# A change to a kernel

A Trainium2 kernel in raw Bass. Each change is traced through the code before it is run; then its result is given, and at the end why.

## The inputs

The reference program's inputs, by name, type and shape:

~~~text
L0_attn_hidden_states: float32 [16, 256, 128]
L0_attn_Wq: float32 [128, 128]
L0_attn_bq: float32 [128]
L0_attn_Wk: float32 [128, 128]
L0_attn_bk: float32 [128]
L0_attn_Wv: float32 [128, 128]
L0_attn_bv: float32 [128]
L0_attn_W1: float32 [128, 128]
L0_attn_b1: float32 [128]
L0_attn_W2: float32 [128, 16]
L0_attn_b2: float32 [16]
L0_ffn_router_w: float32 [32, 128]
L0_ffn_router_bias: float32 [32]
L0_ffn_gate_w: float32 [32, 128, 128]
L0_ffn_up_w: float32 [32, 128, 128]
L0_ffn_down_w: float32 [32, 128, 128]
L0_ffn_sgate_w: float32 [512, 128]
L0_ffn_sup_w: float32 [512, 128]
L0_ffn_sdown_w: float32 [128, 512]
L1_attn_ln1_g: float32 [128]
L1_attn_ln1_b: float32 [128]
L1_attn_ln2_g: float32 [128]
L1_attn_ln2_b: float32 [128]
L1_attn_time_decay: float32 [128]
L1_attn_time_first: float32 [128]
L1_attn_time_mix_k: float32 [128]
L1_attn_time_mix_v: float32 [128]
L1_attn_time_mix_r: float32 [128]
L1_attn_att_Wk: float32 [128, 128]
L1_attn_att_Wv: float32 [128, 128]
L1_attn_att_Wr: float32 [128, 128]
L1_attn_att_Wo: float32 [128, 128]
L1_attn_cm_k: float32 [128]
L1_attn_cm_r: float32 [128]
L1_attn_ffn_Wk: float32 [512, 128]
L1_attn_ffn_Wr: float32 [128, 128]
L1_attn_ffn_Wv: float32 [128, 512]
L1_ffn_shared_w1: float32 [512, 128]
L1_ffn_shared_w2: float32 [128, 512]
L1_ffn_experts_w1: float32 [8, 512, 128]
L1_ffn_experts_w2: float32 [8, 128, 512]
L1_ffn_gate_w: float32 [8, 128]
~~~

## The kernel

This version passes the check below. Parts that the changes do not touch are left out, as marked.

~~~python
import itertools
from contextlib import ExitStack
import numpy as np
import concourse.bass as bass
from concourse import mybir
F32 = mybir.dt.float32
F32R = mybir.dt.float32r
BF16 = mybir.dt.bfloat16
I32 = mybir.dt.int32
ALU = mybir.AluOpType
ACT = mybir.ActivationFunctionType
AX = mybir.AxisListType
P = 128
NB, T = 16, 256
TILES = NB * T // P
GROUPS = 8
TPG = TILES // GROUPS
GW = TPG * P
# ... lines 19 to 24 stand in the diff
VC = 2 * HD + 2
# ... lines 26 to 29 left out
ROWS0 = -(-(K0 * TILES // 2 + E0 - 1) // TPG) * GW
ROWS1 = -(-(K1 * TILES // 2 + E1 - 1) // TPG) * GW
# ... lines 32 to 34 left out
LN_EPS = 1e-5
# ... lines 36 to 38 left out
FROM = 1
# ... lines 40 to 42 left out
def at(tile, start, size=P):
    return tile[:, bass.ds(start, size)]
# ... lines 45 to 65 left out
    def __init__(self, eng, sem, base=0):
        self.eng, self.sem, self.base, self.n = eng, sem, base, 0
    def mark(self, ins):
        self.n += 1
        ins.then_inc(self.sem, 1)
    def wait(self):
        self.eng.wait_ge(self.sem, FROM + self.base + self.n)
# ... lines 73 to 75 left out
def build(nc, a, out):
    top = ExitStack()
    with top:
        def keep(name, cols, dt=F32, rows=P):
            return top.enter_context(nc.sbuf_tensor(name, [rows, cols], dt))
        ready, taken, spent = [], [], []
        def ready_semaphores(n):
            engines = (nc.sync, nc.scalar, nc.vector, nc.gpsimd, nc.tensor)
            for i in range(n):
                ready.append(nc.alloc_semaphore(f"ready_{next(serial)}"))
# ... lines 86 to 90 left out
        def plain_semaphore(name):
            return nc.alloc_semaphore(f"{name}_{next(serial)}")
# ... lines 93 to 101 left out
        serial = itertools.count()
# ... lines 103 to 109 stand in the diff
        mean = keep("mean", TILES)
        rstd = keep("rstd", TILES)
        spread = keep("spread", TILES)
        root_tmp = keep("root_tmp", 2 * TILES)
        g_stats, g_mv = keep("g_stats", TPG * 6), keep("g_mv", TPG * 2)
        g_rstd, g_var = (keep(n, TPG) for n in ("g_rstd", "g_var"))
# ... lines 116 to 124 stand in the diff
            c.mark(nc.vector.tensor_tensor(mean_, s[:, :, 1], s[:, :, 4], ALU.add))
# ... lines 126 to 223 left out
            rwkv(nc, a, locals())
# ... lines 225 to 231 stand in the diff
        def sb(name, cols, dt=F32, rows=P):
            return phase.enter_context(nc.sbuf_tensor(name, [rows, cols], dt))
        PR = 2 * HR
# ... lines 235 to 243 left out
        with ExitStack() as s:
            def tb(name, cols, dt=F32, rows=P):
                return s.enter_context(nc.sbuf_tensor(name, [rows, cols], dt))
            sem = lambda n: env["semaphore"](n)
            ps = [s.enter_context(nc.psum_tensor(f"ps{i}", [P, GW], F32)) for i in range(8)]
# ... lines 249 to 251 left out
            w2 = tb("w2", PR)
            b = {n: tb(f"b_{n}", 1) for n in ("bv", "b1")}
# ... lines 254 to 260 stand in the diff
            vstat, vmean = tb("vstat", BPG * 6), tb("vmean", BPG)
# ... lines 262 to 266 left out
            qk_ps, qk_sb, turned_ps, turned_sb = map(sem, ("qk_ps", "qk_sb", "turned_ps", "turned_sb"))
            up_ps = {x: sem(f"up_{x}_ps") for x in "qk"}
            up_sb = {x: sem(f"up_{x}_sb") for x in "qk"}
            pr_ps = {x: sem(f"pr_{x}_ps") for x in "qk"}
            pr_sb = {x: sem(f"pr_{x}_sb") for x in "qk"}
# ... lines 272 to 277 left out
            with nc.Block() as block:
                @block.sync
                def _(sp):
# ... lines 281 to 284 left out
                    for i, n in enumerate("qk"):
                        sp.dma_start(w_qk[:, i * P:(i + 1) * P], a["W" + n]).then_inc(weights, 16)
                        sp.dma_start(b_qk[:, i * P:(i + 1) * P],
                                     a["b" + n].rearrange("c o -> o c").partition_broadcast(P)).then_inc(weights, 16)
                    sp.wait_ge(cleared, FROM + 4)
                    for r in range(2):
                        sp.dma_start(w2[:, r * HR:r * HR + HEADS], a["W2"]).then_inc(weights, 16)
                        sp.dma_start(b2[r * HR:r * HR + HEADS, :], a["b2"]).then_inc(weights, 16)
# ... lines 293 to 299 stand in the diff
                    nc.gpsimd.memset(w2[:, :], 0.0).then_inc(cleared, 1)
# ... lines 301 to 305 left out
                def _(pe):
# ... lines 307 to 335 left out
                    def step(g, u):
                        if not is_at(g, GROUPS):
                            pe.wait_ge(v_sb, FROM + g)
                            nc.tensor.matmul(ps[2][:, :], w["Wv"][:, :], at(h_fm, g * GW, GW),
# ... lines 340 to 346 stand in the diff
                                pe.wait_ge(up_sb[x], FROM + g)
                                pe.wait_ge(pr_sb[x], FROM + g - 1)
                                nc.tensor.matmul(down[x][0:PR, :], w2[:, :], gelu[x][:, :],
# ... lines 350 to 359 left out
                def _(act):
                    for rows, first in ((slice(0, HR), 0), (slice(HR, PR), HR), (slice(PR, P), 0)):
                        nc.scalar.activation(pick[rows, :].rearrange("p (h t) -> p h t", t=P),
# ... lines 363 to 369 stand in the diff
                            act.wait_ge(fm_ps, FROM + g2 * 2 + u + 1)
                            nc.scalar.activation(at(h_fm, g2 * (2 * GW) + u * GW, GW), ps[6 + u][:, :],
                                                 ACT.Copy).then_inc(fm_sb, 1)
# ... lines 373 to 379 stand in the diff
                            ACT.Copy).then_inc(turned_sb, 1)
# ... lines 381 to 488 left out
            def tb(name, cols, dt=F32, rows=P):
                return s.enter_context(nc.sbuf_tensor(name, [rows, cols], dt))
# ... lines 491 to 783 left out
# ... lines 784 to 790 stand in the diff
    pre = f"e{layer}_"
    LW = E + 8
    NP, PT, GPP = 2, TILES // 2, GROUPS // 2
    PE_COLS = PT * E
    JT = -(-(K * PT + E - 1) // TPG) * TPG
    JQ = JT // TPG
# ... lines 797 to 814 stand in the diff
    with ExitStack() as s:
        def tb(name, cols, dt=F32, rows=P):
            return s.enter_context(nc.sbuf_tensor(pre + name, [rows, cols], dt))
        def bank(name, n=1):
            return s.enter_context(nc.psum_tensor(pre + "ps_" + name, [P, n * GW], F32))
        SPLIT = (("sgate0", SH * P), ("sup0", SH * P)) if gated else (("sw1", SH * P),)
        w_hi = {n: tb(n + "_hi", c, F32R) for n, c in SPLIT}
        w_lo = {n: tb(n + "_lo", c, F32R) for n, c in SPLIT}
        w_down = tb("w_down", SH * P)
        w_all = tb("w_all", E * WE)
        router, bias = tb("router", E), tb("bias", E) if gated else None
# ... lines 826 to 829 left out
        ADDED, SCALED, NORMED = (0, 0, 0) if gated else (GPP, 2, 2)
# ... lines 831 to 835 left out
        count, padded, ends, base = (tb(n, E) for n in ("count", "padded", "ends", "base"))
# ... lines 837 to 839 left out
        place8 = tb("place8", TILES * 8)
        rows_of = env["rows_of0"] if gated else tb("rows_of", TILES * K, I32)
        tile_cols = tb("tile_cols", NP * JT, I32, rows=1)
# ... lines 843 to 849 stand in the diff
        h_fm = [tb(f"h_fm{i}", GW) for i in range(OWN)]
        with ExitStack() as lent:
            def early(name, dt=F32):
# ... lines 853 to 859 stand in the diff
            x_hi, x_lo = ([tb(f"{n}{i}", GW, F32R) for i in range(2)] for n in ("x_hi", "x_lo"))
            w_low = tb("w_low", E * CH1 * P, F32R)
            low_cols = tb("low_cols", NP * JT, I32, rows=1)
            up_rounded, up_lo, up_made, x_rest = map(sem, ("up_rounded", "up_lo", "up_made", "x_rest"))
        L = logits[:, :].rearrange("p (t e) -> p t e", e=LW)
        R = left[:, :].rearrange("p (t e) -> p t e", e=LW)
        B = best[:, :].rearrange("p (t e) -> p t e", e=8)
        C = chosen[:, :].rearrange("p (t e) -> p t e", e=8)
        M = mask[:, :].rearrange("p (t e) -> p t e", e=E)
        G = gates[:, :].rearrange("p (t e) -> p t e", e=E)
        PL = places[:, :].rearrange("p (t e) -> p t e", e=E)
        P8 = place8[:, :].rearrange("p (t e) -> p t e", e=8)
# ... lines 872 to 879 left out
        small, big, staged = map(sem, ("small", "big", "staged"))
        hi_made, lo_made, constants = map(sem, ("hi_made", "lo_made", "constants"))
# ... lines 882 to 889 left out
        scattered = [plain(f"scattered{i}") for i in range(GROUPS)]
        loaded = [sem(f"loaded{i}") for i in range(XB)]
        stored = [sem(f"stored{i}") for i in range(YB)]
        gathered = [plain(f"gathered{i}") for i in range(GB)]
        x_ps, x_sb, first_ps, t_silu, t_hidden, h_ps, h_sb, y_ps, y_sb = map(
            sem, ("x_ps", "x_sb", "first_ps", "t_silu", "t_hidden", "h_ps", "h_sb", "y_ps", "y_sb"))
        combined, own = sem("combined"), sem("own")
        c_loaded = sem("c_loaded") if gated else None
        normed, x_ready = sem("normed"), sem("x_ready")
# ... lines 899 to 901 left out
        def bank_x(n):
            return ring[(3 * (n - TURN_X) + 1) % 4] if gated else ps_x[0]
# ... lines 904 to 907 left out
        def tile(x, t):
            return x[:, t * P:(t + 1) * P]
        def group(x, g):
            return x[:, g * GW:(g + 1) * GW]
        with nc.Block() as block:
            @block.sync
            def _(sp):
                sp.dma_start(router[:, :], a["router" if gated else "gate_w1"]).then_inc(small, 16)
# ... lines 916 to 922 stand in the diff
                    sp.dma_start(w_all[:, i * WC:(i + 1) * WC],
                                 a["w0" if gated else "w1"][:, i * WC:(i + 1) * WC]).then_inc(big, 16)
                if gated:
                    for n in RWKV_IN:
                        sp.dma_start(env["c_in"][n][:, :], a[n]).then_inc(c_loaded, 16)
                sp.wait_ge(lo_made, FROM + len(SPLIT))
                def load(n):
                    part, q = divmod(n, JQ)
                    if q == 0:
                        for g in range(part * GPP, (part + 1) * GPP):
# ... lines 933 to 952 stand in the diff
                                     group(x_tok, g).rearrange("p (b u c) -> p b u c", u=TPB, c=P)).then_inc(
                                         x_stats_done, 16)
                    sp.wait_ge(x_stats_done, FROM + 16 * GROUPS)
                else:
                    for i in range(YB):
                        sp.wait_ge(stored[i], FROM + 16 * ((QUADS - 1 - i) // YB + 1))
                    sp.wait_ge(c_loaded, FROM + 16 * len(RWKV_IN))
            @block.gpsimd
            def _(pool):
# ... lines 962 to 966 left out
                nc.gpsimd.memset(flow3[:, :, 1:PT], 1.0).then_inc(constants, 1)
                nc.gpsimd.iota(tile_start[:, 0:1], pattern=[[P * P, 1]], base=0, channel_multiplier=P,
                               allow_small_or_imprecise_dtypes=True).then_inc(constants, 1)
                pool.wait_ge(constants, FROM + 6)
                nc.gpsimd.affine_select(out=later[:, :], in_=later[:, :], compare_op=ALU.is_ge, fill=0.0, base=0,
# ... lines 972 to 1003 stand in the diff
            def _(pe):
                def turn(g):
                    if g >= NORMED:
# ... lines 1007 to 1013 stand in the diff
# ... lines 1014 to 1106 left out
                def turn_x(q):
                    pe.wait_ge(loaded[q % XB], FROM + 16 * (q // XB + 1))
                    if gated:
                        pe.wait_ge(y_sb if q == JQ else h_sb, FROM + (q if q == JQ else max(q - TURN_X - TURN_H, 0)))
# ... lines 1111 to 1118 stand in the diff
                    pe.wait_ge(x_sb, FROM + n + 1)
# ... lines 1120 to 1200 left out
            def combine_slot(n):
# ... lines 1202 to 1208 stand in the diff
                def norm_y(g):
                    act.wait_ge(y_scaled, FROM + 1)
                    for t in range(g * TPG, (g + 1) * TPG):
                        last = nc.scalar.activation(tile(y_tok, t), tile(y_tok, t), ACT.Identity,
                                                    bias=shift_y[:, t:t + 1], scale=scale_y[:, t:t + 1])
                    last.then_inc(y_normed, 1)
                def norm_x(g):
# ... lines 1216 to 1222 stand in the diff
                    act.wait_ge(fm_ps, FROM + g + 1)
                    nc.scalar.activation(h_fm[g][:, :], ps_t[:, :], ACT.Copy).then_inc(fm_sb, 1)
# ... lines 1225 to 1326 left out
                for n in range(0 if gated else QUADS * TPG + TURN_H):
                    if n < QUADS * TPG:
                        silu_out(n)
                    if n >= TURN_H:
# ... lines 1331 to 1336 stand in the diff
                cs, cr = Chain(dve, stats_own), Chain(dve, root_own)
                def add_x(g):
                    dve.wait_ge(y_normed, FROM + g + 1 - ADDED)
                    nc.vector.tensor_tensor(group(x_tok, g), group(x_tok, g), group(y_tok, g), ALU.add).then_inc(x_added, 1)
# ... lines 1341 to 1422 left out
                def place(part):
# ... lines 1424 to 1427 left out
                    c.link(nc.vector.tensor_tensor(PL[:, t0:t1], upto[:, :].rearrange("p (e t) -> p t e", t=PT), rank, ALU.add))
                    c.link(nc.vector.scalar_tensor_tensor(PL[:, t0:t1], PL[:, t0:t1], 1.0, M, ALU.add, ALU.mult))
# ... lines 1430 to 1435 stand in the diff
                    c.link(nc.vector.tensor_reduce(owner[:, :], below[:, :], axis=AX.X, op=ALU.add))
                    c.link(nc.vector.tensor_scalar(owner[:, :], owner[:, :], float(E - 1), float(WE), ALU.min, ALU.mult))
# ... lines 1438 to 1537 left out
                shared_out(GROUPS - 1)
# ... lines 1539 to 1557 stand in the diff
                    g_stats, g_mv, g_rstd = env["g_stats"], env["g_mv"], env["g_rstd"]
                    env["group_stats"](cn, y, g_stats)
                    yield
                    cn.wait()
# ... lines 1562 to 1577 left out
                def advance(steps):
                    while residuals and steps != 0:
                        if next(residuals[0], residuals) is residuals:
                            residuals.pop()
                        elif steps:
                            steps -= 1
# ... lines 1584 to 1589 left out
                def x_rest_out(q):
                    dve.wait_ge(x_sb, FROM + q + 1)
                    dve.wait_ge(first_ps, FROM + max(q - 1, 0) * TPG)
                    nc.vector.tensor_tensor(x_lo[q % 2][:, :], bank_x(q)[:, :], x_hi[q % 2][:, :].bitcast(F32),
                                            ALU.subtract).then_inc(x_rest, 1)
# ... lines 1595 to 1602 stand in the diff
                    x_rest_out(0)
                for n in range(steps):
                    if gated:
                        if n < QUADS:
                            hidden_out(n)
                        advance(6)
                    elif n >= DOWN and (n - DOWN) % TPG == TPG - 1:
                        y_out((n - DOWN) // TPG)
# ... lines 1611 to 1630 stand in the diff
    KINDS = 4
    names = ("k", "v", "r")
    with ExitStack() as s:
        def tb(name, cols, dt=F32, rows=P):
            return s.enter_context(nc.sbuf_tensor("c_" + name, [rows, cols], dt))
# ... lines 1636 to 1641 left out
        sem = lambda n: env["semaphore"]("c_" + n)
# ... lines 1643 to 1648 left out
        rstd, scale1 = roots[:, 0:TILES], roots[:, TILES:2 * TILES]
# ... lines 1650 to 1661 left out
        gate, prod = tb("gate", GW), tb("prod", GW)
        ps_t = [bank(f"t{i}") for i in range(2)]
        ps_kvr = [bank(f"kvr{i}") for i in range(2)]
        ps_f = [bank(f"f{i}") for i in range(2)]
        ps_o, ps_v = bank("o"), bank("v")
        GPP, PT, GB = GROUPS // 2, TILES // 2, 2 * TPG
        rows_of0, weight0 = env["rows_of0"], env["weight0"]
        got = [tb(f"got{i}", K0 * P) for i in range(GB)]
# ... lines 1670 to 1672 left out
        gathered = [env["plain_semaphore"](f"c_gathered{i}") for i in range(GB)]
        combined, tail_own, t_scaled, t_normed = map(sem, ("combined", "tail_own", "t_scaled", "t_normed"))
        shared2, rests_made, weights_made = map(sem, ("shared2", "rests_made", "weights_made"))
        FEEDS = ("cm_k", "cm_r")
        loaded, derived, chain0, scaled1 = map(sem, ("loaded", "derived", "chain0", "scaled1"))
        rows1, h_rows, fm1_ps, xa_ready, kvr_ps, kvr_sb = map(
            sem, ("rows1", "h_rows", "fm1_ps", "xa_ready", "kvr_ps", "kvr_sb"))
        gaps_made, widened, exped, wkv_ready, o_ps, o_sb = map(
            sem, ("gaps_made", "widened", "exped", "wkv_ready", "o_ps", "o_sb"))
# ... lines 1682 to 1691 left out
        def group(x, g):
# ... lines 1693 to 1698 stand in the diff
            @block.sync
            def _(sp):
                for n in ("ffn_Wk", "ffn_Wv"):
                    sp.dma_start(mats[n][:, :], a[n]).then_inc(loaded, 16)
                sp.wait_ge(loaded, FROM + 32)
            @block.vector
            def _(dve):
# ... lines 1706 to 1799 left out
                def output_ratio(g):
                    co.mark(nc.vector.reciprocal(den[:, :], den[:, :]))
                    co.wait()
                    co.link(nc.vector.scalar_tensor_tensor(num[:, :], kvr["r"][g % 2][:, :], 1.0, num[:, :], ALU.add, ALU.mult))
                    nc.vector.scalar_tensor_tensor(wkv[g % 2][:, :], num[:, :], 0.5, den[:, :], ALU.mult,
                                                   ALU.mult).then_inc(wkv_ready, 1)
# ... lines 1806 to 1815 stand in the diff
                    nc.vector.scalar_tensor_tensor(shift2[:, :], g_mv[:, :].rearrange("p (t s) -> p t s", s=2)[:, :, 0], -1.0,
                                                   g_rstd[:, :], ALU.mult, ALU.mult).then_inc(scaled2, 1)
                def product(g):
# ... lines 1819 to 1821 left out
                    nc.vector.scalar_tensor_tensor(prod[:, :], gate[:, :], 1.0, ps_v[:, :], ALU.add,
# ... lines 1823 to 1829 stand in the diff
                    for t in range(TPG):
                        o = (g * TPG + t) * 6
                        nc.vector.bn_stats(stats[:, o:o + 6], tile(y_tok, g, t)).then_inc(stats_done, 1)
# ... lines 1833 to 1923 left out
            def _(act):
                nc.scalar.activation(decay[:, :], vec["time_decay"][:, :], ACT.Exp).then_inc(derived, 1)
                def rows_in(g):
                    act.wait_ge(scaled1, FROM + (1 if g < GPP else (g - GPP) // 2 + 2))
                    for t in range(TPG):
                        last = nc.scalar.activation(tile(y_tok, g, t), tile(x_tok, g, t), ACT.Identity,
# ... lines 1930 to 1936 stand in the diff
                    act.wait_ge(ready, FROM + g + 1)
                    act.wait_ge(used, FROM + len(names_) * g)
                    for n in names_:
                        last = nc.scalar.activation(b3(rest[n][:, :]), b3(src[g % 2][:, :], W1T)[:, :, 0:T], ACT.Identity,
                                                    scale=rest_of[n][:, :])
# ... lines 1942 to 1967 left out
                def exps(g):
# ... lines 1969 to 1975 left out
                    nc.scalar.activation(e[:, :], e[:, :], ACT.Exp, scale=-1.0).then_inc(exped, 1)
# ... lines 1977 to 1983 stand in the diff
                    act.wait_ge(fm2_ps, FROM + g + 1)
                    act.wait_ge(f_mixed, FROM + 2 * max(g - 1, 0))
                    nc.scalar.activation(b3(xc[g % 2][:, :], W1T)[:, :, 1:W1T], b3(ps_t[1][:, :]), ACT.Identity,
                                         bias=vec["ln2_b"][:, :], scale=vec["ln2_g"][:, :]).then_inc(xc_ready, 1)
                def front_norm_y(g):
                    act.wait_ge(front_scaled, FROM + 1)
                    for t in range(TPG):
                        last = nc.scalar.activation(tile(y_tok, g, t), tile(y_tok, g, t), ACT.Identity,
                                                    bias=col(shift_y1, g, t), scale=col(scale_y1, g, t))
                    last.then_inc(front_normed, 1)
# ... lines 1994 to 2000 stand in the diff
# ... lines 2001 to 2121 left out
    gate, up, down = (f("L0_ffn_" + n).transpose(2, 0, 1) for n in ("gate_w", "up_w", "down_w"))
# ... lines 2123 to 2135 left out
    first = f("L1_ffn_experts_w1").transpose(2, 0, 1)
# ... lines 2137 to 2149 left out
~~~

## The check

Each version is built for the chip and then run in the instruction-level simulator with its race detector on. The run must end, and the outputs must be finite and agree with the reference within bounds. A version can fail by a data race, a semaphore race, a deadlock, NaN or inf, wrong values, a read of memory that it has not written, or a refusal by the build. The simulator fills memory that was never written with NaN and refuses most reads of bytes that still belong to an earlier tile.

## Change 1, to the kernel above

~~~diff
--- before.py
+++ after.py
@@ -19,6 +19,8 @@
 BPG = GW // T
 TPB = T // P
 N = TILES * P
+HW = P + 2
+NO_ROW = 2 * N
 HEADS, HD = 16, 8
 HR = 32
 LO, HI = 16, 16
@@ -103,7 +105,11 @@
         ready_semaphores(116)
         x_tok = keep("x_tok", N)
         y_tok = keep("y_tok", N)
-        h_tok = keep("h_tok", N)
+        h_wide = keep("h_wide", TILES * HW)
+        def h_rows(t0, n):
+            return h_wide[:, t0 * HW:(t0 + n) * HW].rearrange("p (t c) -> p t c", c=HW)[:, :, 0:P]
+        def h_row(t):
+            return h_wide[:, t * HW:t * HW + P]
         ident = keep("ident", P)
         ones = keep("ones", P)
         stats = keep("stats", TILES * 6)
@@ -116,9 +122,9 @@
         scale_y1, shift_y1, shift_x1 = (keep(n, TILES) for n in ("scale_y1", "shift_y1", "shift_x1"))
         rows_of0, weight0 = keep("rows_of0", TILES * K0, I32), keep("weight0", K0 * TILES)
         ys0 = nc.dram_tensor("e0_ys1", (ROWS0, P), F32, kind="Internal").ap()
-        zeros = keep("zeros", P)
-        sorted_rows = [[nc.dram_tensor(f"e{layer}_xs{i}", (n, P), F32, kind="Internal").ap() for i in range(2)]
-                       for layer, n in enumerate((ROWS0, ROWS1))]
+        zeros = keep("zeros", HW)
+        sorted_rows = [[nc.dram_tensor(f"e{layer}_xs{i}", (n, wide), F32, kind="Internal").ap() for i in range(2)]
+                       for layer, (n, wide) in enumerate(((ROWS0, P), (ROWS1, HW)))]
         rows_cleared = [nc.alloc_semaphore(f"e{layer}_rows_cleared") for layer in range(2)]
         def merge_stats(c, st, mean_, var_, tmp_, count):
             s = st.rearrange("p (t s) -> p t s", s=6)
@@ -225,7 +231,7 @@
         phase_over()
         routed(nc, a, locals(), 1)
 def attention0(nc, a, env):
-    x_tok, y_tok, h_tok = env["x_tok"], env["y_tok"], env["h_tok"]
+    x_tok, y_tok, h_tok = env["x_tok"], env["y_tok"], env["h_wide"]
     ident, ones = env["ident"], env["ones"]
     phase = ExitStack()
     with phase:
@@ -254,7 +260,7 @@
             b2 = tb("b2", 1, rows=PR)
             h_fm = tb("h_fm", N)
             qk_tok = tb("qk_tok", LO * 2 * P)
-            rows_fm = {"q": h_tok, "k": y_tok}
+            rows_fm = {"q": h_tok[:, 0:N], "k": y_tok[:, :]}
             v_fm, v_cent = tb("v_fm", GW), tb("v_cent", GW)
             gelu = {x: tb(f"gelu_{x}", GW) for x in "qk"}
             part_weight = tb("part_weight", 1)
@@ -293,7 +299,8 @@
                     for rows, done in zip(env["sorted_rows"], env["rows_cleared"]):
                         for x in rows:
                             sp.dma_start(x.rearrange("(p n) c -> p n c", p=P),
-                                         env["zeros"][:, :].unsqueeze(1).broadcast_to([P, x.shape[0] // P, P])).then_inc(
+                                         env["zeros"][:, 0:x.shape[1]].unsqueeze(1).broadcast_to(
+                                             [P, x.shape[0] // P, x.shape[1]])).then_inc(
                                              done, 16)
                 @block.gpsimd
                 def _(pool):
@@ -340,7 +347,7 @@
                                              start=True, stop=True).then_inc(v_ps, 1)
                             for x in "qk":
                                 pe.wait_ge(up_sb[x], FROM + g)
-                                nc.tensor.matmul(up[x][:, :], w["W1"][:, :], at(rows_fm[x], g * GW, GW),
+                                nc.tensor.matmul(up[x][:, :], w["W1"][:, :], rows_fm[x][:, bass.ds(g * GW, GW)],
                                                  start=True, stop=True).then_inc(up_ps[x], 1)
                         if not is_at(g, 0):
                             for x in "qk":
@@ -363,7 +370,7 @@
                                              ident[rows, first:first + HEADS].unsqueeze(2).broadcast_to(
                                                  [rows.stop - rows.start, HEADS, P]), ACT.Copy).then_inc(pick_made, 1)
                     nc.scalar.activation(q_parts[PR:P, :].rearrange("p (t c) -> p t c", c=P),
-                                         env["zeros"][PR:P, :].unsqueeze(1).broadcast_to([P - PR, TILES, P]),
+                                         env["zeros"][PR:P, 0:P].unsqueeze(1).broadcast_to([P - PR, TILES, P]),
                                          ACT.Copy).then_inc(rows_cleared, 1)
                     with act.Fori(0, GROUPS // 2) as g2:
                         for u in range(2):
@@ -373,7 +380,7 @@
                     for n in range(2 * NTURN):
                         half, x, hq = n // NTURN, n % NTURN // (NTURN // 2), n % (NTURN // 2)
                         act.wait_ge(turned_ps, FROM + n + 1)
-                        dst = rows_fm["qk"[x]][:, :].rearrange("p (b h t) -> p h b t", h=HEADS, t=HI)
+                        dst = rows_fm["qk"[x]].rearrange("p (b h t) -> p h b t", h=HEADS, t=HI)
                         nc.scalar.activation(
                             dst[:, hq * TPG:(hq + 1) * TPG, half * NB // 2:(half + 1) * NB // 2, :],
                             ps[2 + n % 2][:, :].rearrange("p (h b t) -> p h b t", h=TPG, t=HI),
@@ -784,7 +791,8 @@
 WE0, WE1 = 3 * P, 2 * CH1 * P
 BIG = float(2 ** 30)
 def routed(nc, a, env, layer):
-    x_tok, y_tok, h_tok, ident = (env[n] for n in ("x_tok", "y_tok", "h_tok", "ident"))
+    x_tok, y_tok, ident = (env[n] for n in ("x_tok", "y_tok", "ident"))
+    h_row = env["h_row"]
     stats, mean, rstd, spread = (env[n] for n in ("stats", "mean", "rstd", "spread"))
     gated = layer == 0
     E, K, SH, WE = ((E0, K0, SH0, WE0), (E1, K1, CH1, WE1))[layer]
@@ -797,18 +805,18 @@
     QUADS = NP * JQ
     ROWS = JT * P
     SU = GROUPS * SH
-    XB, YB, GB, LAG = 4, 4, 4 if gated else 5, 9 if gated else 6
+    XB, YB, GB, LAG = 4, 4, 4, 9
     TURN_X, TURN_H, DOWN = 2, 2, 3 if gated else 4
     BEHIND = 2
     TURN_AT = (9, 12, 15, 18)
     AT_TOTALS, AT_RANKS, AT_OWNERS = (17, 19, 22) if gated else (23, 26, 29)
     xs, cleared = env["sorted_rows"][layer], env["rows_cleared"][layer]
     assert ROWS == (ROWS0, ROWS1)[layer]
-    ys = [nc.dram_tensor(f"{pre}ys{i}", (ROWS, P), F32, kind="Internal").ap() for i in range(1 if gated else NP)]
+    XW = P if gated else HW
     if gated:
-        assert ROWS == ROWS0
-        ys.append(env["ys0"])
-    OVER = NP - 1 if gated else NP
+        ys = [nc.dram_tensor(f"{pre}ys0", (ROWS, P), F32, kind="Internal").ap(), env["ys0"]]
+    else:
+        token_rows = nc.dram_tensor(f"{pre}token_rows", (K * N + ROWS + 2, P), F32, kind="Internal").ap()
     RUNS = ((0, JQ), (JQ, QUADS)) if gated else ((0, QUADS),)
     sem = lambda n: env["semaphore"](pre + n)
     plain = lambda n: env["plain_semaphore"](pre + n)
@@ -843,7 +851,7 @@
         pick, weight = tb("pick", PE_COLS), env["weight0"] if gated else tb("weight", K * TILES)
         HB, TB = 4, 2 if gated else 3
         hidden, h_turned = ([tb(f"{n}{i}", GW) for i in range(k)] for n, k in (("hidden", HB), ("h_turned", TB)))
-        x_rows = [tb(f"x_rows{i}", GW) for i in range(XB)]
+        x_rows = [tb(f"x_rows{i}", TPG * XW) for i in range(XB)]
         w_stage = x_rows[:len(SPLIT)]
         OWN = 4 if gated else GROUPS
         h_hi, h_lo = ([tb(f"{n}{i}", GW, F32R) for i in range(OWN)] for n in ("h_hi", "h_lo"))
@@ -853,7 +861,15 @@
                 return [lent.enter_context(nc.sbuf_tensor(f"{pre}{name}{g}", [P, GW], dt)) for g in range(OWN, GROUPS)]
             h_hi, h_lo, h_fm = h_hi + early("h_hi", F32R), h_lo + early("h_lo", F32R), h_fm + early("h_fm")
         y_rows = [tb(f"y_rows{i}", GW) for i in range(YB)]
-        got = [tb(f"got{i}", K * P) for i in range(GB)]
+        RW = (1 if gated else TPG) * K * P
+        got = [tb(f"got{i}", RW) if gated else env["h_wide"][:, i * RW:(i + 1) * RW] for i in range(GB)]
+        if not gated:
+            place_of, token_row = tb("place_of", JT), tb("token_row", QUADS * TPG, I32)
+            as_second, unused = ([tb(f"{n}{i}", TPG) for i in range(2)] for n in ("as_second", "unused"))
+            p_shift = tb("p_shift", TILES)
+            tags, rows_known, rows_own, p_scaled, p_normed = map(
+                sem, ("tags", "rows_known", "rows_own", "p_scaled", "p_normed"))
+            sent = [plain(f"sent{i}") for i in range(YB)]
         if gated:
             x_turned = [tb(f"x_turned{i}", GW) for i in range(2)]
         else:
@@ -916,7 +932,7 @@
                 if gated:
                     sp.dma_start(bias[:, :], a["router_bias"].partition_broadcast(P)).then_inc(small, 16)
                 for i, (n, c) in enumerate(SPLIT):
-                    sp.dma_start(w_stage[i][:, :], a[n]).then_inc(staged, 16)
+                    sp.dma_start(w_stage[i][:, 0:c], a[n]).then_inc(staged, 16)
                 sp.dma_start(w_down[:, :], a["sdown0" if gated else "sw2"]).then_inc(big, 16)
                 WC = E // 4 * WE
                 for i in range(4):
@@ -933,20 +949,39 @@
                             sp.wait_ge(scattered[g], 16 * TPG * K)
                     if n >= XB:
                         sp.wait_ge(x_ps, FROM + n - XB + 1)
-                    sp.dma_start(x_rows[n % XB][:, :].rearrange("p (t c) -> p t c", c=P),
+                        if not gated:
+                            sp.wait_ge(rows_known, FROM + n - XB + 1)
+                    sp.dma_start(x_rows[n % XB][:, :].rearrange("p (t c) -> p t c", c=XW),
                                  xs[part][q * GW:(q + 1) * GW].rearrange("(t p) c -> p t c", p=P)).then_inc(
                                      loaded[n % XB], 16)
                 def store(m):
                     sp.wait_ge(y_sb, FROM + m + 1)
                     sp.dma_start(ys[m // JQ][m % JQ * GW:(m % JQ + 1) * GW].rearrange("(t p) c -> p t c", p=P),
                                  y_rows[m % YB][:, :].rearrange("p (t c) -> p t c", c=P)).then_inc(stored[m % YB], 16)
-                for first, end in RUNS:
+                def token_order(g):
+                    if g % GPP == 0:
+                        last = (g // GPP + 1) * JQ
+                        for i in range(YB):
+                            sp.wait_ge(sent[i], 16 * TPG * ((last - 1 - i) // YB + 1))
+                    if g >= GB:
+                        sp.wait_ge(combined, FROM + (g - GB + 1) * TPG)
+                    sp.dma_start(got[g % GB][:, :].rearrange("p (t c) -> p t c", t=TPG),
+                                 token_rows[g * K * GW:(g + 1) * K * GW].rearrange("(t p k) c -> p t (k c)", p=P, k=K)
+                                 ).then_inc(gathered[g % GB], 16)
+                for first, end in RUNS if gated else ():
                     for n in range(first, end + LAG):
                         if n < end:
                             load(n)
                         if n - LAG >= first:
                             store(n - LAG)
                 if not gated:
+                    for n in range(QUADS):
+                        load(n)
+                        if n in (JQ + 6, JQ + 7):
+                            for i in range(2):
+                                token_order(2 * (n - JQ - 6) + i)
+                    for g in range(GPP, GROUPS):
+                        token_order(g)
                     for g in range(GROUPS):
                         sp.wait_ge(x_ready, FROM + g + 1)
                         sp.dma_start(env["out"][g * BPG:(g + 1) * BPG].rearrange("b (u p) c -> p b u c", p=P),
@@ -972,32 +1007,46 @@
                                         pattern=[[-1, P]], channel_multiplier=1).then_inc(constants, 1)
                 for i, (n, c) in enumerate(SPLIT):
                     pool.wait_ge(staged, FROM + 16 * len(SPLIT))
-                    nc.gpsimd.tensor_copy(w_hi[n][:, :], w_stage[i][:, :]).then_inc(hi_made, 1)
+                    nc.gpsimd.tensor_copy(w_hi[n][:, :], w_stage[i][:, 0:c]).then_inc(hi_made, 1)
                     pool.wait_ge(hi_made, FROM + i + 1)
-                    nc.gpsimd.tensor_tensor(w_lo[n][:, :], w_stage[i][:, :], w_hi[n][:, :].bitcast(F32),
+                    nc.gpsimd.tensor_tensor(w_lo[n][:, :], w_stage[i][:, 0:c], w_hi[n][:, :].bitcast(F32),
                                             ALU.subtract).then_inc(lo_made, 1)
                 if gated:
                     env["renew_semaphores"](pool)
                 pool.wait_ge(cleared, 16 * NP)
+                if not gated:
+                    nc.gpsimd.iota(env["h_wide"][:, :].rearrange("p (t c) -> p t c", c=HW)[:, :, P:P + 1],
+                                   pattern=[[K * P, TILES]], base=-NO_ROW, channel_multiplier=K,
+                                   allow_small_or_imprecise_dtypes=True).then_inc(tags, 1)
+                    nc.gpsimd.iota(place_of[:, :], pattern=[[P, JT]], base=1, channel_multiplier=1,
+                                   allow_small_or_imprecise_dtypes=True).then_inc(tags, 1)
+                    pool.wait_ge(tags, FROM + 2)
                 for part in range(NP):
                     pool.wait_ge(placed, FROM + part + 1)
                     for t in range(part * PT, (part + 1) * PT):
                         for k in range(K):
                             nc.gpsimd.indirect_dma_start(
                                 out=xs[part], out_offset=bass.IndirectOffsetOnAxis(ap=rows_of[:, t * K + k:t * K + k + 1], axis=0),
-                                in_=tile(h_tok, t), in_offset=None, bounds_check=ROWS - 1).then_inc(scattered[t // TPG], 16)
+                                in_=env["h_wide"][:, t * HW:t * HW + XW], in_offset=None, bounds_check=ROWS - 1).then_inc(scattered[t // TPG], 16)
                         if (t + 1) * K % 8 == 0:
                             pool.wait_ge(scattered[t // TPG], 16 * K * (t % TPG + 1))
-                for part in range(OVER):
-                    last = (part + 1) * JQ
+                for n in range(0 if gated else QUADS * TPG):
+                    q, t = divmod(n, TPG)
+                    if t == 0:
+                        pool.wait_ge(rows_known, FROM + q + 1)
+                        pool.wait_ge(y_sb, FROM + q + 1)
+                    nc.gpsimd.indirect_dma_start(
+                        out=token_rows, out_offset=bass.IndirectOffsetOnAxis(ap=token_row[:, n:n + 1], axis=0),
+                        in_=tile(y_rows[q % YB], t), in_offset=None, bounds_check=K * N + ROWS + 1).then_inc(sent[q % YB], 16)
+                if gated:
                     for i in range(YB):
-                        pool.wait_ge(stored[i], FROM + 16 * ((last - 1 - i) // YB + 1))
-                    for t in range(part * PT, (part + 1) * PT):
+                        pool.wait_ge(stored[i], FROM + 16 * ((JQ - 1 - i) // YB + 1))
+                    for t in range(PT):
                         if t >= GB:
                             pool.wait_ge(combined, FROM + t - GB + 1)
                         for k in range(K):
                             nc.gpsimd.indirect_dma_start(
-                                out=got[t % GB][:, k * P:(k + 1) * P], out_offset=None, in_=ys[part],
+                                out=got[t % GB][:, k * P:(k + 1) * P], out_offset=None, in_=ys[0],
                                 in_offset=bass.IndirectOffsetOnAxis(ap=rows_of[:, t * K + k:t * K + k + 1], axis=0),
                                 bounds_check=ROWS - 1).then_inc(gathered[t % GB], 16)
             @block.tensor
@@ -1007,7 +1056,7 @@
                         pe.wait_ge(h_ready, FROM + g + 1 - NORMED)
                     pe.wait_ge(fm_sb, FROM + g)
                     for t in range(TPG):
-                        last = nc.tensor.transpose(ps_t[:, t * P:(t + 1) * P], tile(h_tok, g * TPG + t), ident[:, :])
+                        last = nc.tensor.transpose(ps_t[:, t * P:(t + 1) * P], h_row(g * TPG + t), ident[:, :])
                     last.then_inc(fm_ps, 1)
                 def route(g):
                     if g == 0:
@@ -1111,8 +1160,7 @@
                     else:
                         pe.wait_ge(x_rest, FROM + q)
                     for t in range(TPG):
-                        o = slice(t * P, (t + 1) * P)
-                        last = nc.tensor.transpose(bank_x(q)[:, o], x_rows[q % XB][:, o], ident[:, :])
+                        last = nc.tensor.transpose(tile(bank_x(q), t), x_rows[q % XB][:, t * XW:t * XW + P], ident[:, :])
                     last.then_inc(x_ps, 1)
                 def gate_up(n):
                     pe.reg_load(cols[n % 4], tile_cols[0:1, n * TPG:(n + 1) * TPG])
@@ -1202,7 +1250,7 @@
                 if gated:
                     trio, i = divmod(n - JQ - 2, 3)
                     return 2 * trio + i if trio >= 0 and i < 2 and 2 * trio + i < PT else None
-                trio, i = divmod(n - JT - 12, 3)
+                trio, i = divmod(n - JT - 14, 3)
                 return 2 * trio + i if trio >= 0 and i < 2 and 2 * trio + i < PT else None
             @block.scalar
             def _(act):
@@ -1216,7 +1264,7 @@
                     if g // 2 >= SCALED:
                         act.wait_ge(x_scaled, FROM + g // 2 + 1 - SCALED)
                     for t in range(g * TPG, (g + 1) * TPG):
-                        last = nc.scalar.activation(tile(h_tok, t), tile(x_tok, t), ACT.Identity,
+                        last = nc.scalar.activation(h_row(t), tile(x_tok, t), ACT.Identity,
                                                     bias=shift_x[:, t:t + 1], scale=rstd[:, t:t + 1])
                     last.then_inc(h_ready, 1)
                 def turned(g):
@@ -1331,6 +1379,12 @@
                         h_out(n - TURN_H)
                     if n % TPG == 1 and n // TPG + 1 < QUADS:
                         x_out(n // TPG + 1)
+                for g in range(0 if gated else GPP, 0 if gated else GROUPS):
+                    act.wait_ge(p_scaled, FROM + (g - GPP) // 2 + 1)
+                    for t in range(g * TPG, (g + 1) * TPG):
+                        last = nc.scalar.activation(tile(y_tok, t), tile(y_tok, t), ACT.Identity,
+                                                    bias=p_shift[:, t:t + 1], scale=rstd[:, t:t + 1])
+                    last.then_inc(p_normed, 1)
             @block.vector
             def _(dve):
                 c = Chain(dve, dve_own)
@@ -1430,6 +1484,9 @@
                     for t in range(t0, t1):
                         c.mark(nc.vector.max(P8[:, t], PL[:, t]))
                     c.wait()
+                    if not gated:
+                        c.mark(nc.vector.tensor_copy(
+                            env["h_wide"][:, :].rearrange("p (t c) -> p t c", c=HW)[:, t0:t1, P + 1:HW], P8[:, t0:t1, 0:1]))
                     c.link(nc.vector.tensor_scalar(rows_of[:, t0 * K:t1 * K].rearrange("p (t k) -> p t k", k=K),
                                                    P8[:, t0:t1, 0:K], -1.0, None, ALU.add))
                     dve.sem_inc(placed, 1)
@@ -1539,19 +1596,50 @@
                 weights = itertools.chain(weigh(0), weigh(1))
                 cc = Chain(dve, own)
                 def combine(t):
-                    dve.wait_ge(gathered[t % GB], 16 * K * (t // GB + 1))
+                    if gated:
+                        dve.wait_ge(gathered[t % GB], 16 * K * (t // GB + 1))
+                        rows = got[t % GB]
+                    else:
+                        g, i = divmod(t, TPG)
+                        dve.wait_ge(gathered[g % GB], 16 * (g // GB + 1))
+                        rows = got[g % GB][:, i * K * P:(i + 1) * K * P]
                     y = tile(y_tok, t)
                     for k in range(K):
-                        ins = nc.vector.scalar_tensor_tensor(y, got[t % GB][:, k * P:(k + 1) * P],
+                        ins = nc.vector.scalar_tensor_tensor(y, rows[:, k * P:(k + 1) * P],
                                                              weight[:, k * TILES + t:k * TILES + t + 1], y,
                                                              ALU.mult, ALU.add)
                         if k < K - 1:
                             cc.link(ins)
                     ins.then_inc(combined, 1)
-                    if t % TPG == TPG - 1:
+                    if t < PT and t % TPG == TPG - 1:
                         advance(None)
                         residuals.append(residual(t // TPG))
+                    if t >= PT and t % (2 * TPG) == 2 * TPG - 1:
+                        advance(None)
+                        residuals.append(pair_residual(t // (2 * TPG)))
                 cn, residuals = Chain(dve, normed), []
+                def pair_residual(pair):
+                    t0, t1 = 2 * pair * TPG, 2 * (pair + 1) * TPG
+                    cols = slice(t0, t1)
+                    dve.wait_ge(combined, FROM + t1)
+                    for t in range(t0, t1):
+                        cn.mark(nc.vector.bn_stats(stats[:, t * 6:t * 6 + 6], tile(y_tok, t)))
+                        if t % 2:
+                            yield
+                    cn.wait()
+                    yield from env["merge_steps"](cn, stats[:, t0 * 6:t1 * 6], mean[:, cols], rstd[:, cols], spread[:, cols],
+                                                  P // 2)
+                    cn.mark(nc.vector.tensor_scalar(spread[:, cols], rstd[:, cols], 1.0 / P, LN_EPS, ALU.mult, ALU.add))
+                    yield
+                    cn.wait()
+                    yield from env["inverse_root_steps"](cn, rstd[:, cols], spread[:, cols], env["root_tmp"][:, cols])
+                    nc.vector.scalar_tensor_tensor(p_shift[:, cols], mean[:, cols], -1.0, rstd[:, cols], ALU.mult,
+                                                   ALU.mult).then_inc(p_scaled, 1)
+                    yield
+                    for g in range(2 * pair, 2 * pair + 2):
+                        dve.wait_ge(p_normed, FROM + g - GPP + 1)
+                        nc.vector.tensor_tensor(group(x_tok, g), group(x_tok, g), group(y_tok, g), ALU.add).then_inc(x_ready, 1)
+                        yield
                 def residual(g):
                     y = group(y_tok, g)
                     dve.wait_ge(combined, FROM + (g + 1) * TPG)
@@ -1595,8 +1683,23 @@
                 def y_out(q):
                     dve.wait_ge(y_ps, FROM + (q + 1) * TPG)
                     if q >= YB:
-                        dve.wait_ge(stored[q % YB], FROM + 16 * (q // YB))
+                        dve.wait_ge(sent[q % YB], 16 * TPG * (q // YB))
                     nc.vector.tensor_copy(y_rows[q % YB][:, :], bank_y(q)[:, :]).then_inc(y_sb, 1)
+                def rows_to_tokens(q):
+                    if q == 0:
+                        dve.wait_ge(tags, FROM + 2)
+                    dve.wait_ge(loaded[q % XB], FROM + 16 * (q // XB + 1))
+                    tag = x_rows[q % XB][:, :].rearrange("p (t c) -> p t c", c=XW)
+                    places_ = place_of[:, q % JQ * TPG:(q % JQ + 1) * TPG]
+                    second_, unused_ = as_second[q % 2][:, :], unused[q % 2][:, :]
+                    nc.vector.tensor_tensor(second_, tag[:, :, P + 1], places_, ALU.not_equal)
+                    nc.vector.scalar_tensor_tensor(unused_, tag[:, :, P + 1], 0.0, places_, ALU.is_equal,
+                                                   ALU.mult).then_inc(rows_own, 1)
+                    dve.wait_ge(rows_own, FROM + 2 * q + 1)
+                    nc.vector.tensor_tensor(second_, second_, unused_, ALU.add).then_inc(rows_own, 1)
+                    dve.wait_ge(rows_own, FROM + 2 * q + 2)
+                    nc.vector.scalar_tensor_tensor(token_row[:, q * TPG:(q + 1) * TPG], tag[:, :, P], float(NO_ROW),
+                                                   second_, ALU.add, ALU.add).then_inc(rows_known, 1)
                 dve.wait_ge(sum_out, FROM + GROUPS)
                 steps = QUADS + DOWN if gated else QUADS * TPG + DOWN
                 if not gated:
@@ -1611,20 +1714,23 @@
                     if not gated:
                         if n % TPG == 2 and n // TPG + 1 < QUADS:
                             x_rest_out(n // TPG + 1)
+                        if n % TPG == 0 and n // TPG < QUADS:
+                            rows_to_tokens(n // TPG)
                         advance(4)
                     if n % (1 if gated else 4) == 0:
                         next(weights, None)
                     if combine_slot(n) is not None:
                         combine(combine_slot(n))
-                late = [t for t in range(OVER * PT) if t not in map(combine_slot, range(steps))]
+                late = [t for t in range(PT if gated else TILES) if t not in map(combine_slot, range(steps))]
                 for t in late:
                     combine(t)
-                    advance(None)
+                    advance(None if gated else 2)
                 advance(None)
                 if gated:
                     dve.wait_ge(x_stats_done, FROM + PT)
 def rwkv(nc, a, env):
-    x_tok, y_tok, h_tok, ident = env["x_tok"], env["y_tok"], env["h_tok"], env["ident"]
+    x_tok, y_tok, ident = env["x_tok"], env["y_tok"], env["ident"]
+    h_row = env["h_row"]
     stats, mean, spread, root_tmp = (env[n] for n in ("stats", "mean", "spread", "root_tmp"))
     g_stats, g_mv, g_rstd, g_var = (env[n] for n in ("g_stats", "g_mv", "g_rstd", "g_var"))
     W1T = T + 1
@@ -1693,6 +1799,10 @@
             return x[:, g * GW:(g + 1) * GW]
         def tile(x, g, t):
             return x[:, (g * TPG + t) * P:(g * TPG + t + 1) * P]
+        def t3(x):
+            return x.rearrange("p (t c) -> p t c", c=P)
+        def h_group(g):
+            return env["h_rows"](g * TPG, TPG)
         def col(x, g, t):
             return x[:, g * TPG + t:g * TPG + t + 1]
         with nc.Block() as block:
@@ -1806,10 +1916,11 @@
                 def attended(g):
                     dve.wait_ge(o_ps, FROM + g + 1)
                     dve.wait_ge(h_rows, FROM + g + 1)
-                    nc.vector.tensor_tensor(group(h_tok, g), ps_o[:, :], group(h_tok, g), ALU.add).then_inc(o_sb, 1)
+                    nc.vector.tensor_tensor(h_group(g), t3(ps_o[:, :]), h_group(g), ALU.add).then_inc(o_sb, 1)
                     dve.wait_ge(o_sb, FROM + g + 1)
                     dve.wait_ge(rows2, FROM + g)
-                    env["group_stats"](cn, group(h_tok, g), g_stats)
+                    for t in range(TPG):
+                        cn.mark(nc.vector.bn_stats(g_stats[:, t * 6:t * 6 + 6], h_row(g * TPG + t)))
                     yield
                     cn.wait()
                     yield from env["group_root_steps"](cn, g_stats, g_mv, g_rstd, g_var, mid_tmp[:, :])
@@ -1823,7 +1934,7 @@
                                                    ALU.mult).then_inc(prod_ready, 1)
                 def rows_out(g):
                     dve.wait_ge(prod_ready, FROM + g + 1)
-                    nc.vector.scalar_tensor_tensor(group(y_tok, g), prod[:, :], 0.5, group(h_tok, g), ALU.mult,
+                    nc.vector.scalar_tensor_tensor(t3(group(y_tok, g)), t3(prod[:, :]), 0.5, h_group(g), ALU.mult,
                                                    ALU.add).then_inc(y_out, 1)
                     yield
                     dve.wait_ge(y_out, FROM + g + 1)
@@ -1930,7 +2041,7 @@
                                                     bias=col(shift1, g, t), scale=col(scale1, g, t))
                     last.then_inc(rows1, 1)
                     for t in range(TPG):
-                        last = nc.scalar.activation(tile(h_tok, g, t), tile(x_tok, g, t), ACT.Identity,
+                        last = nc.scalar.activation(h_row(g * TPG + t), tile(x_tok, g, t), ACT.Identity,
                                                     bias=col(shift0, g, t), scale=col(rstd, g, t))
                     last.then_inc(h_rows, 1)
                 def shares(g, src, names_, ready, used):
@@ -1977,7 +2088,7 @@
                 def rows_mid(g):
                     act.wait_ge(scaled2, FROM + g + 1)
                     for t in range(TPG):
-                        last = nc.scalar.activation(tile(y_tok, g, t), tile(h_tok, g, t), ACT.Identity,
+                        last = nc.scalar.activation(tile(y_tok, g, t), h_row(g * TPG + t), ACT.Identity,
                                                     bias=shift2[:, t:t + 1], scale=g_rstd[:, t:t + 1])
                     last.then_inc(rows2, 1)
                 def turned_mid(g):
@@ -1994,7 +2105,7 @@
                 def front_norm_x(g):
                     act.wait_ge(front_ready, FROM + g // 2 + 1)
                     for t in range(TPG):
-                        last = nc.scalar.activation(tile(h_tok, g, t), tile(x_tok, g, t), ACT.Identity,
+                        last = nc.scalar.activation(h_row(g * TPG + t), tile(x_tok, g, t), ACT.Identity,
                                                     bias=col(shift_x1, g, t), scale=col(x_rstd, g, t))
                     last.then_inc(front_rows, 1)
                 def tail_normed(j):
~~~

### Trace

1. Hunks in order.
- Constants `HW` = 130 and `NO_ROW` = 2N = 8192.
- `h_tok` becomes `h_wide`, 32 rows of 130 columns. `zeros` and the layer-1 `sorted_rows` widen to 130.
- attention0: `rows_fm` holds APs, and `zeros` is sliced.
- routed: GB becomes 4 and LAG 9; `token_rows` replaces the layer-1 `ys`; `x_rows` is TPG*XW wide; layer-1 `got` aliases `h_wide`; five ready semaphores and four `sent` are added.
- sync: loads also wait `rows_known`, and `token_order` replaces store.
- gpsimd: tag iotas, and sends of y rows into `token_rows`; the gathers remain for gated only.
- PE and ACT: slices of `h_row`, a `p_normed` loop, and `combine_slot` offset 14.
- DVE: tag copy, `rows_to_tokens`, `pair_residual`, combine from `got`.
- rwkv: strided views of `h_wide`.

2. Layout of `h_wide`. TILES=32, TPG=4, GW=512, so it has 4160 columns. The two-way tag implies K=2, giving RW = 4*2*128 = 1024; four slots end at 4096, inside 4160. In attention0 `h_tok[:, 0:N]` also fits. The layer-1 row is `h_wide[:, t*130 : t*130+130]`, matching xs rows of 130. Layer 0 scatters 128 columns, so it never reads unwritten tag columns.

3. Who writes the tag columns before the scatter? Column P comes from the iota: `pattern=[[K * P, TILES]]`, base -8192, multiplier 2, which is 2*token-8192. Pool waits `tags` FROM+2 before scattering. Column P+1 comes from the DVE copy of `P8[:, t0:t1, 0:1]`, which is marked. The following `c.link` is used elsewhere in front of dependent reads, so it waits for the count, and only then does `dve.sem_inc(placed, 1)` run. Both columns are ready at `pool.wait_ge(placed, ...)`. The shapes agree at [128,16,1].

4. Token row values. `place_of` = 1 + 128*j + p, the one-based place. The row for k=0 has the tag equal to its place, so second=0 and row = 2*token. The k=1 row differs, giving 2*token+1. A cleared row has tags 0,0, so second = 1, unused = place, and the row is 8192+1+place. With place at most ROWS the largest is 8193+ROWS, equal to the bounds check `K * N + ROWS + 1` in a tensor of that plus one rows. These values stay below 2^24, so fp32 is exact.

5. Do padding rows collide? Within a part every place is unique. Across parts, quad q and quad q+JQ can hit one spare row. `y_out(m)` waits `sent[m % YB]` at 64*(m//4), and DVE runs every earlier y_out first, so all sends through m-4 are done. JT is at least K*PT=32, so JQ is at least 8 and the pair is ordered. The send itself waits `y_sb` q+1.

6. Chain inside `rows_to_tokens`. The first `tensor_tensor` carries no increment, while the second instruction increments `rows_own`. Is the write to `second_` covered? The Trainium skill (TensorE page) calls VectorE strict FIFO, and its VectorE page requires a semaphore for a same-engine read-after-write, adding that one intervening op also removes the stale read. Here both stand: the scalar_tensor_tensor intervenes and its completion is awaited at 2q+1. Next, 2q+2 covers the sum. For q=0, 1 and QUADS-1 the targets 1,2; 3,4; 2*QUADS-1, 2*QUADS match two increments per quad.

7. `x_rows` reuse. load(n) for n>=4 waits `x_ps` and `rows_known` at n-3, so quad n-4's transpose and tag reads are over. DVE calls `rows_to_tokens(q)` at step 4q, needing load(q), whose waits for `x_ps` and `rows_known` need quad q-4. There is no cycle. Transposes use `t * XW:t * XW + P`, which skips the tags.

8. SP order around token_order. Load JQ+6 needs `rows_known` JQ+3, made at DVE step 4JQ+8. token_order(0) then needs all part-0 sends; the last y_out of part 0 is at step 4+4(JQ-1)+3 = 4JQ+3. Load JQ+7 needs DVE step 4JQ+12. The first combine is at JT+14 = 4JQ+14, and tile 8 (group 2) is at JT+26. Every SP prerequisite precedes the combine that would block it, so no cycle closes. The final slot, JT+36, is below 2JT+4.

9. Sent thresholds. For part 0, slot i waits 64 times the number of its quads below JQ. The next quad on that slot cannot send until the former 64 have landed, so early increments cannot make up the count. `gathered[g % 4]` is 16 for g below 4 and 32 later; token_order(4) waits `combined` 4 first.

10. Does token_order overwrite `h_wide` bytes still in use? load(JQ) waits every part-1 `scattered` total on SP, and token_order follows it. The scatters follow `placed`, which follows routing and the transposes. Part-0 scatters were awaited at load(0). All readers of the rows and both tag writers are ordered.

11. DRAM overlap. Part-0 token_order reads rows 0..4095 while part-1 sends write rows 4096..8191 or above 8193. These are disjoint by value. Only a detector that charged an indirect write to the whole tensor would object. All 8192 token rows have a writer, and spare rows are never read.

12. Late residuals. late = 16..31. `pair_residual` starts at t=23 and t=31 after `advance(None)`, so the list holds one generator. It waits `combined` 24 or 32 and writes columns 16..23 or 24..31 of stats, mean and rstd; ACT waits `p_scaled` 1 or 2, and DVE waits `p_normed` 1..4. ACT reaches that loop after its own main loop, which has no wait on late combines in the printed lines. `x_ready` counts four from `residual`, then four more in group order. The bodies of `merge_steps` and `inverse_root_steps` are left out.

13. Other users of changed names. `y_out` names `sent`, defined only for layer 1, and the printed loop calls it only under `elif`. `ys` is used by store, called only for gated. `XW` and `got` exist in both layers. The lists that `early` returns are empty in layer 1 because OWN=GROUPS, so the new `tb` buffers there alias no lent buffer.

14. rwkv operands. `h_group` and `t3(ps_o[:, :])` are both [128,4,128], with one PSUM input on VectorE, which is legal. bn_stats per tile marks `cn`, which is waited before the roots. `env["h_rows"]` is the function, and the local semaphore of that name is separate.

15. Space and semaphores. Layer 1 drops five 1 KiB `got` buffers against small additions; other phases grow by about 264 bytes. Five more ready semaphores come out of 116, whose allocation is left out, so that stays open.

16. Weighing. No step found a race, miscount or illegal operand. The riskiest access is token_order's write over `h_wide`, closed by `sp.wait_ge(scattered[g], 16 * TPG * K)`. Residual risks are the indirect writes to one shared `token_rows` and the ready-semaphore budget. The forecast is a pass.

Verdict before the run: it passes the check (chance of passing: 72 in 100).

### Result

The version passed the check. It also gave the right result on a Trainium2 chip.

## Why change 1 passed

A near version deadlocked:

~~~text
DeadlockException: Deadlock detected!
simulate(): machine quiescent with 9 timeline(s) still parked — deadlock:
  Core 0: PE waits for DVE, DVE waits for ACT, ACT waits for PE.
  The program has branches, so an instruction said to be still to come may never run.
  Core 0: PE is stuck at I-17795 (EventSemaphore, just before kernel.py:1204): ready_8 (Sem108) is 20 and must be >= 21. DVE I-19753 (TensorTensor, kernel.py:1681) would add 1, but comes 15 instructions after I-19726, where DVE is stuck.
[cut]
~~~

From that version to this one:

~~~diff
--- before.py
+++ after.py
@@ -1380,6 +1380,6 @@
                     if n % TPG == 1 and n // TPG + 1 < QUADS:
                         x_out(n // TPG + 1)
-                for g in range(0 if gated else GROUPS):
-                    act.wait_ge(p_scaled, FROM + g // 2 + 1)
+                for g in range(0 if gated else GPP, 0 if gated else GROUPS):
+                    act.wait_ge(p_scaled, FROM + (g - GPP) // 2 + 1)
                     for t in range(g * TPG, (g + 1) * TPG):
                         last = nc.scalar.activation(tile(y_tok, t), tile(y_tok, t), ACT.Identity,
@@ -1612,8 +1612,8 @@
                             cc.link(ins)
                     ins.then_inc(combined, 1)
-                    if gated and t % TPG == TPG - 1:
+                    if t < PT and t % TPG == TPG - 1:
                         advance(None)
                         residuals.append(residual(t // TPG))
-                    if not gated and t % (2 * TPG) == 2 * TPG - 1:
+                    if t >= PT and t % (2 * TPG) == 2 * TPG - 1:
                         advance(None)
                         residuals.append(pair_residual(t // (2 * TPG)))
@@ -1638,5 +1638,5 @@
                     yield
                     for g in range(2 * pair, 2 * pair + 2):
-                        dve.wait_ge(p_normed, FROM + g + 1)
+                        dve.wait_ge(p_normed, FROM + g - GPP + 1)
                         nc.vector.tensor_tensor(group(x_tok, g), group(x_tok, g), group(y_tok, g), ALU.add).then_inc(x_ready, 1)
                         yield
~~~

The likeliest break is VectorE waiting on ScalarE inside the main loop. `pair_residual` waits on `p_normed`, which ScalarE raises only in a loop after its own main loop. That loop needs TensorE, and TensorE needs `x_rest_out` from the VectorE loop.

`if t >= PT and t % (2 * TPG) == 2 * TPG - 1` keeps it right. `combine_slot` yields only tiles below PT, so tiles 16 to 31 are all `late`, and pairs 2 and 3 start after VectorE has issued its whole main loop. Tiles below PT use `residual`, as before.

The near version used pairs for every tile. Pair 0 is appended at t=7, in slot n=JT+24, and `advance(4)` then drives it to `p_normed`. ScalarE is still in its main loop. The message gives the cycle PE→DVE→ACT→PE, with VectorE stuck 15 instructions before the TensorTensor that would raise `ready_8` from 20 to 21. By the hunk offsets line 1681 is the `tensor_tensor` of `x_rest_out`, so `ready_8` is `x_rest`. TensorE's waiting line is left out.

The rule comes from code and message: an in-order engine must not wait for work that another engine issues only after needing this engine's later instructions. The ranges starting at GPP and the `- GPP` counts fit the smaller set.

The trace in hindsight. The forecast was right. Step 12 decided it, with late = 16..31 and ScalarE's loop after its main loop, though it never named the cycle that `t >= PT` prevents; step 16 ranked the `h_wide` overwrite above it.



Step 3 leaned on the unprinted body of `link`, step 2 inferred K=2, step 10 rested partly on unprinted readers, and step 12 on the unprinted bodies of the functions that ScalarE's main loop calls, the unprinted rest of `residual`, and the bodies of `merge_steps` and `inverse_root_steps`. The pass settles the semaphore budget of step 15 and the detector doubt of step 11.

To carry over. When a generator advanced inside one engine's main loop gains a wait on another engine's trailing loop, find the first trip that can reach that wait, and check that everything the other engine still needs to reach the awaited increment is issued before it.
